# A change to a kernel

A Trainium2 kernel in Tile for eight cores. Each change is traced through the code before it is run; then its result is given, and at the end why.

## The inputs

From the reference program:

~~~python
kernel_name = 'mk_seq_preln_d1_jaxref_r8_865fb7'
~~~

The reference program's inputs, by name, type and shape, before any split over the cores:

~~~text
L0_attn_hidden_states: bfloat16 [8, 256, 256]
L0_attn_wq: bfloat16 [2048, 256]
L0_attn_wk: bfloat16 [512, 256]
L0_attn_wv: bfloat16 [512, 256]
L0_attn_wo: bfloat16 [256, 2048]
L0_attn_wq_s: bfloat16 [2048, 256]
L0_attn_wk_s: bfloat16 [512, 256]
L0_attn_wv_s: bfloat16 [512, 256]
L0_attn_wo_s: bfloat16 [256, 2048]
L0_ffn_gate_kernel: bfloat16 [256, 8]
L0_ffn_w0_kernel: bfloat16 [8, 256, 512]
L0_ffn_w1_kernel: bfloat16 [8, 256, 512]
L0_ffn_wo_kernel: bfloat16 [8, 512, 256]
~~~

## The kernel

This version passes the check below.

~~~python
import numpy as np
import ml_dtypes
from concourse import bass, mybir
from concourse.libnrt import PhysicalAddress, get_dma_mask_from_physical, logical_to_physical_core_id
F32 = mybir.dt.float32
BF = mybir.dt.bfloat16
AF = mybir.ActivationFunctionType
ALU = mybir.AluOpType
MESH = ("core_a", "core_b", "hbm")
SLOTS = 64
def input_shard_spec():
    return {"L0_attn_hidden_states": (MESH, None, None)}
def _consts():
    inv = 1.0 / 500000.0 ** (np.arange(0, 64, 2, dtype=np.float64) / 64)
    ang = np.arange(256, dtype=np.float64)[None, :] * inv[:, None]
    cos = np.tile(np.cos(ang), (4, 1))
    sin = np.tile(np.sin(ang), (4, 1))
    mask = np.where(np.arange(128)[:, None] > np.arange(128)[None, :], -1e30, 0.0)
    tri = np.triu(np.ones((128, 128)))
    slot = np.tile(np.arange(1, SLOTS + 1, dtype=np.float64), (128, 1))
    return np.concatenate([cos, cos, -sin, sin, np.eye(128), mask, mask, mask, mask, tri, slot], axis=1).astype(ml_dtypes.bfloat16)
def _address(arm, rank):
    logical = arm.logical - arm.logical % 8 + rank
    return PhysicalAddress.from_phys(logical_to_physical_core_id(logical, arm.node_id_4) % 128, node_id=arm.node_id_4)
def kernel(tc, ins, outs):
    nc = tc.nc
    x_d = ins["L0_attn_hidden_states"]
    out_d = outs[0]
    cst_d = nc.inline_tensor(_consts(), name="rope_ident")
    groups = [list(range(8))]
    from contextlib import ExitStack
    with ExitStack() as ctx:
        cp = ctx.enter_context(tc.sbuf_pool(name="cp", bufs=1))
        wp = ctx.enter_context(tc.sbuf_pool(name="wp", bufs=1))
        sm = ctx.enter_context(tc.sbuf_pool(name="sm", bufs=2))
        x_sb = cp.tile([128, 2, 256], BF, name="x_sb")
        nc.sync.dma_start(out=x_sb[:], in_=x_d[0].rearrange("(q p) c -> p q c", p=128))
        idt = cp.tile([128, 640], BF, name="idt")
        nc.scalar.dma_start(out=idt[:], in_=cst_d[:, 1024:1664])
        ident = idt[:, 0:128]
        cst = cp.tile([128, 1024], BF, name="cst")
        coscos = cst[:, 0:512].rearrange("p (a b) -> p a b", a=2)
        sinsin = cst[:, 512:1024].rearrange("p (a b) -> p a b", a=2)
        nc.scalar.preload_act_table(AF.Exp)
        wk_n = wp.tile([128, 4, 256], BF, name="wk_n")
        wq_n = [wp.tile([128, 4, 256], BF, name=f"wq_n{b}") for b in range(2)]
        wq_v = ins["L0_attn_wq"][:, :].rearrange("(n b p) c -> n p b c", p=128, n=4)
        nc.scalar.dma_start(out=wk_n[:], in_=ins["L0_attn_wk"][:, :].rearrange("(b p) c -> p b c", p=128))
        for b in range(2):
            nc.scalar.dma_start(out=wq_n[b][:], in_=wq_v[b])
        nc.scalar.dma_start(out=cst[:], in_=cst_d[:, 0:1024])
        wq_p = wp.tile([128, 2048], BF, name="wq_p")
        wq_g = ins["L0_attn_wq"][1024:2048, :].rearrange("(i jh d) c -> i d jh c", i=4, d=32)
        for i in range(4):
            nc.sync.dma_start(out=wq_p[32 * i:32 * i + 32, :].rearrange("p (a c) -> p a c", c=256), in_=wq_g[i])
        wqT = wp.tile([128, 2, 1024], BF, name="wqT")
        wqT1 = wp.tile([128, 16, 128], BF, name="wqT1")
        wvT = wp.tile([128, 2, 512], BF, name="wvT")
        woT = wp.tile([128, 16, 256], BF, name="woT")
        nc.sync.dma_start_transpose(out=wvT[:], in_=ins["L0_attn_wv"][:, :])
        nc.sync.dma_start_transpose(out=wqT1[:], in_=wq_p[:])
        nc.sync.dma_start_transpose(out=woT[:], in_=ins["L0_attn_wo"][:, :])
        gk = cp.tile([128, 2, 8], BF, name="gk")
        nc.sync.dma_start(out=gk[:], in_=ins["L0_ffn_gate_kernel"][:, :].rearrange("(k p) e -> p k e", p=128))
        dsp = cp.tile([128, 128 + SLOTS], BF, name="dsp")
        nc.sync.dma_start(out=dsp[:], in_=cst_d[:, 1664:1792 + SLOTS])
        w0, w1, wo = [], [], []
        for e in range(8):
            for lst, nm, k in ((w0, "w0", 2), (w1, "w1", 2), (wo, "wo", 4)):
                t = wp.tile([128, k, 1024 // k], BF, name=f"{nm}_{e}")
                nc.sync.dma_start(out=t[:], in_=ins[f"L0_ffn_{nm}_kernel"][e].rearrange("(k p) m -> p k m", p=128))
                lst.append(t)
        nhalf = cp.tile([128, 1], F32, name="nhalf")
        nc.gpsimd.memset(nhalf[:], -0.5)
        v_sb = cp.tile([128, 2, 8, 65], BF, name="v_sb")
        nc.gpsimd.memset(v_sb[:, :, :, 64:65], 1.0)
        def stats(src, q):
            st = sm.tile([128, 6], F32, name="st", tag="st", bufs=4)
            nc.vector.bn_stats(out=st[:], in_=src[:, q, :])
            return spread_of(st)
        def spread_of(st):
            mv = sm.tile([128, 2], F32, name="mv", tag="mv", bufs=4)
            rs = sm.tile([128, 1], F32, name="rs", tag="rs", bufs=4)
            nc.vector.bn_aggr(out=mv[:], in_=st[:])
            nc.vector.tensor_scalar(out=rs[:], in0=mv[:, 1:2], scalar1=1e-5, scalar2=None, op0=ALU.add)
            nc.gpsimd.tensor_tensor(out=rs[:], in0=rs[:], in1=nhalf[:], op=ALU.pow)
            return mv, rs
        def scale(dst, src, q, mv, rs):
            return nc.vector.tensor_scalar(out=dst[:, q, :], in0=src[:, q, :], scalar1=mv[:, 0:1], scalar2=rs[:, 0:1],
                                           op0=ALU.subtract, op1=ALU.mult)
        xn = cp.tile([128, 2, 256], BF, name="xn")
        for q in range(2):
            xn_ins = scale(xn, x_sb, q, *stats(x_sb, q))
        xnT = cp.tile([128, 2, 256], BF, name="xnT")
        wkT = wp.tile([128, 2, 1024 // 2], BF, name="wkT")
        kR = cp.tile([128, 2, 2, 256], BF, name="kR")
        qR = cp.tile([128, 8, 2, 256], BF, name="qR")
        o_sb = cp.tile([128, 2, 2048], BF, name="o_sb")
        oT = cp.tile([128, 2, 16, 128], BF, name="oT")
        x1 = cp.tile([128, 2, 256], F32, name="x1")
        rl_all = cp.tile([128, 16, 4, 1], F32, name="rl_all")
        ones = cp.tile([128, 1], BF, name="ones")
        nc.vector.memset(ones[:], 1.0)
        with tc.psum_pool(name="psA", bufs=2, reuse_waits="tile") as ps, tc.manual_schedule(engines={mybir.EngineType.PE, mybir.EngineType.Pool}):
            turn = [0]
            def mtile(dt, shape):
                if turn[0] is not None:
                    turn[0] += 1
                    if turn[0] % 2 == 0:
                        return ps.tile(shape, dt, name="ma", tag="a%d" % (turn[0] // 2 % 2), bufs=1)
                return ps.tile(shape, dt, name="m", tag="m", bufs=2)
            def w_transpose(src):
                m = mtile(BF, [128, 2, 512])
                for cc in range(2):
                    for b in range(4):
                        nc.tensor.transpose(m[:, cc, b * 128:(b + 1) * 128], src[:, b, cc * 128:(cc + 1) * 128], ident)
                return m
            def x_transpose():
                m = mtile(BF, [128, 2, 256])
                for q in range(2):
                    for cc in range(2):
                        nc.tensor.transpose(m[:, cc, q * 128:(q + 1) * 128], xn[:, q, cc * 128:(cc + 1) * 128], ident)
                nc.vector.tensor_copy(out=xnT[:], in_=m[:])
            rope_n = [0]
            def rope(m, dst):
                raw = sm.tile([128, 2, 256], BF, name="raw", tag="raw", bufs=4)
                t1 = sm.tile([128, 2, 256], BF, name="t1", tag="t1", bufs=4)
                t2 = sm.tile([128, 2, 256], BF, name="t2", tag="t2", bufs=4)
                nc.scalar.copy(out=raw[:], in_=m[:])
                nc.vector.tensor_tensor(out=t1[:], in0=raw[:], in1=coscos, op=ALU.mult)
                nc.vector.tensor_tensor(out=t2[:], in0=raw[:, ::-1, :], in1=sinsin, op=ALU.mult)
                rope_n[0] += 1
                eng = nc.gpsimd if 4 <= rope_n[0] <= 8 else nc.vector
                eng.tensor_tensor(out=dst, in0=t1[:], in1=t2[:], op=ALU.add)
            def proj(stat):
                m = mtile(F32, [128, 2, 256])
                for h in range(2):
                    for cc in range(2):
                        nc.tensor.matmul(m[:, h, :], lhsT=stat(h, cc), rhs=xnT[:, cc, :],
                                         start=cc == 0, stop=cc == 1)
                return m
            def wk_block():
                m = w_transpose(wk_n)
                for cc in range(2):
                    for G in range(2):
                        nc.scalar.copy(
                            out=wkT[:, cc, G * 256:(G + 1) * 256].rearrange("p (h i d) -> p i h d", h=2, i=4),
                            in_=m[:, cc, G * 256:(G + 1) * 256].rearrange("p (i h d) -> p i h d", i=4, h=2))
            def wq_block(b):
                m = w_transpose(wq_n[b])
                for cc in range(2):
                    dst = wqT[:, cc, :].rearrange("p (jh i d) -> p i jh d", jh=8, i=4)[:, 2 * b:2 * b + 2]
                    src = m[:, cc, :].rearrange("p (i jh d) -> p i jh d", i=2, jh=8)
                    if cc == 0:
                        nc.scalar.copy(out=dst, in_=src)
                    else:
                        nc.vector.tensor_copy(out=dst, in_=src)
            def q_tile(t):
                def stat(h, cc):
                    if t < 4:
                        c0 = t * 256 + h * 128
                        return wqT[:, cc, c0:c0 + 128]
                    return wqT1[:, (t - 4) * 4 + h * 2 + cc, :]
                rope(proj(stat), qR[:, t])
            def k_tile(G):
                rope(proj(lambda h, cc: wkT[:, cc, G * 256 + h * 128:G * 256 + h * 128 + 128]), kR[:, G])
            def v_proj(kt):
                m = mtile(F32, [128, 512])
                for cc in range(2):
                    nc.tensor.matmul(m[:], lhsT=xnT[:, cc, kt * 128:(kt + 1) * 128], rhs=wvT[:, cc, :],
                                     start=cc == 0, stop=cc == 1)
                nc.scalar.copy(out=v_sb[:, kt, :, 0:64], in_=m[:].rearrange("p (g d) -> p g d", g=8))
            def scores(u):
                G, cols = u
                n = len(cols) * 128
                P = sm.tile([128, 4, 512], BF, name="P", tag="P", bufs=3)
                sp = [ps.tile([128, 2, 512], F32, name="s", tag="s", bufs=2) for _ in range(2)]
                c = 0
                while c < len(cols):
                    t, qt, kt = cols[c]
                    w = 2 if cols[c + 1:c + 2] == [(t, qt + 1, kt)] else 1
                    for h in range(2):
                        for i in range(4):
                            r = slice(32 * i, 32 * i + 32)
                            nc.tensor.matmul(sp[i // 2][:, i % 2, c * 128:(c + w) * 128],
                                             lhsT=kR[r, G, h, kt * 128:(kt + 1) * 128],
                                             rhs=qR[r, t, h, qt * 128:(qt + w) * 128],
                                             start=h == 0 and c == 0, stop=False)
                    c += w
                diag = [c for c, (t, qt, kt) in enumerate(cols) if qt == kt]
                runs = [(0, 4)] if len(diag) == 4 else [(c, 1) for c in diag]
                for i in range(4):
                    for c, w in runs:
                        nc.tensor.matmul(sp[i // 2][:, i % 2, c * 128:(c + w) * 128], lhsT=ident,
                                         rhs=idt[:, 128:128 + w * 128], start=False, stop=c == runs[-1][0])
                for pr in range(2):
                    last_exp[0] = nc.scalar.activation(out=P[:, 2 * pr:2 * pr + 2, 0:n], in_=sp[pr][:, :, 0:n],
                                                       func=AF.Exp, scale=0.125)
                return u, P
            def attend(uP):
                (G, cols), P = uP
                for t, qt in sorted({(t, qt) for t, qt, kt in cols}):
                    o = mtile(F32, [128, 4, 65])
                    for i in range(4):
                        for kt in range(qt + 1):
                            c = cols.index((t, qt, kt)) * 128
                            nc.tensor.matmul(o[:, i, :], lhsT=P[:, i, c:c + 128], rhs=v_sb[:, kt, 4 * G + i, :],
                                             start=kt == 0, stop=kt == qt)
                    rl = rl_all[:, t * 2 + qt]
                    nc.vector.reciprocal(out=rl, in_=o[:, :, 64:65])
                    nc.vector.tensor_tensor(out=o_sb[:, qt, :].rearrange("p (g j d) -> p j g d", g=8, j=4)[:, t % 4, 4 * G:4 * G + 4, :],
                                            in0=o[:, :, 0:64], in1=rl.broadcast_to([128, 4, 64]), op=ALU.mult)
            def chunks(G, jp):
                return [(4 * G + i) * 2 + jp for i in range(4)]
            def o_transpose(G, pairs, dve=False):
                m = mtile(BF, [128, 8, 128])
                for x, (jp, qt) in enumerate(pairs):
                    for k, n in enumerate(chunks(G, jp)):
                        nc.tensor.transpose(m[:, x * 4 + k, :], o_sb[:, qt, n * 128:(n + 1) * 128], ident)
                for x, (jp, qt) in enumerate(pairs):
                    dst = oT[:, qt].rearrange("p (g jp) k -> p jp g k", jp=2)[:, jp, 4 * G:4 * G + 4, :]
                    (nc.scalar.copy if x and not dve else nc.vector.tensor_copy)(out=dst, in_=m[:, x * 4:x * 4 + 4])
            proj_out = {}
            def out_proj(qt, n0=0, n1=16):
                if n0 == 0:
                    proj_out[qt] = mtile(F32, [128, 256])
                for n in range(n0, n1):
                    nc.tensor.matmul(proj_out[qt][:], lhsT=oT[:, qt, n, :], rhs=woT[:, n, :], start=n == 0, stop=n == 15)
            def residual(qt):
                nc.vector.tensor_tensor(out=x1[:, qt, :], in0=proj_out[qt][:], in1=x_sb[:, qt, :], op=ALU.add)
            def moments(q):
                st = sm.tile([128, 6], F32, name="st", tag="st", bufs=4)
                nc.vector.bn_stats(out=st[:], in_=x1[:, q, :])
                return st
            def center(q, st):
                mv, rs = spread_of(st)
                nc.vector.tensor_scalar(out=xf[:, q, :], in0=x1[:, q, :], scalar1=mv[:, 0:1], scalar2=None, op0=ALU.subtract)
                return rs
            def high(q, rs):
                nc.vector.tensor_scalar(out=xh[:, q, :], in0=xf[:, q, :], scalar1=rs[:, 0:1], scalar2=None, op0=ALU.mult)
            def low(q, rs):
                nc.vector.scalar_tensor_tensor(out=xl[:, q, :], in0=xf[:, q, :], scalar=rs[:, 0:1], in1=xh[:, q, :],
                                               op0=ALU.mult, op1=ALU.subtract)
            halves = {}
            def x_tr_pe(q, lo=False):
                halves[q, lo] = m = mtile(BF, [128, 2, 128])
                for cc in range(2):
                    nc.tensor.transpose(m[:, cc, :], (xl if lo else xh)[:, q, cc * 128:(cc + 1) * 128], ident)
            def x_tr_out(q, lo=False):
                (nc.scalar.copy if lo else nc.vector.tensor_copy)(out=(xlT if lo else xhT)[:, q], in_=halves[q, lo][:])
            def x_tr(q, lo=False):
                x_tr_pe(q, lo)
                x_tr_out(q, lo)
            def spin(n):
                for k in range(n):
                    nc.tensor.matmul(warm[:, k % 2, :], lhsT=junk[:, 0:128], rhs=junk[:], start=True, stop=True)
            def logits(q):
                m = mtile(F32, [128, 8])
                for n in range(4):
                    nc.tensor.matmul(m[:], lhsT=(xhT, xlT)[n // 2][:, q, n % 2, :], rhs=gk[:, n % 2, :], start=n == 0, stop=n == 3)
                return m
            def top2(m):
                top = sm.tile([128, 8], F32, name="top")
                nc.vector.max(out=top[:], in_=m[:])
                return top
            def select(q, m, top):
                nc.vector.tensor_scalar(out=sel[:, q, :], in0=m[:], scalar1=top[:, 1:2], scalar2=None, op0=ALU.is_ge)
            def keep(m):
                lg = sm.tile([128, 8], F32, name="lg")
                nc.vector.tensor_copy(out=lg[:], in_=m[:])
                return lg
            th = cp.tile([128, 2, 2], F32, name="th")
            def lead(q, top):
                nc.vector.tensor_tensor(out=th[:, q, 0:1], in0=top[:, 0:1], in1=top[:, 1:2], op=ALU.subtract)
                nc.scalar.activation(out=th[:, q, 0:1], in_=th[:, q, 0:1], func=AF.Tanh, scale=0.5)
            def weights(args, gathered=True):
                c1 = sm.tile([128, 2, 8], F32, name="c1")
                for q, lg, top in args:
                    nc.vector.tensor_scalar(out=th[:, q, 1:2], in0=th[:, q, 0:1], scalar1=-0.5, scalar2=0.5, op0=ALU.mult, op1=ALU.add)
                    nc.vector.tensor_scalar(out=c1[:, q, :], in0=lg[:], scalar1=top[:, 0:1], scalar2=th[:, q, 0:1],
                                            op0=ALU.is_equal, op1=ALU.mult)
                for q, lg, top in args:
                    nc.vector.tensor_scalar(out=comb[:, q, :], in0=lg[:], scalar1=top[:, 1:2], scalar2=th[:, q, 1:2],
                                            op0=ALU.is_ge, op1=ALU.mult)
                for q, lg, top in args:
                    nc.vector.tensor_tensor(out=comb[:, q, :], in0=comb[:, q, :], in1=c1[:, q, :], op=ALU.add)
                    if gathered:
                        nc.gpsimd.tensor_tensor(
                            out=Wm[:, q].rearrange("p (a b) k -> p a b k", b=2),
                            in0=Pm[:, q].rearrange("p (a b) k -> p a b k", b=2),
                            in1=pairs(comb[:, q, :], q).unsqueeze(3).broadcast_to([128, 4, 2, SLOTS]), op=ALU.mult)
            def pairs(v, q):
                v = v.rearrange("p (a b) -> p a b", b=2)
                return v[:, :, ::-1] if q else v
            def count(q):
                m = mtile(F32, [128, 8])
                nc.tensor.matmul(m[:], lhsT=dsp[:, 0:128], rhs=sel[:, q, :], start=True, stop=True)
                return m
            def number(q, m):
                nc.vector.tensor_tensor(out=pos[:, q, :], in0=m[:], in1=sel[:, q, :], op=ALU.mult)
            def place(q):
                nc.vector.tensor_tensor(
                    out=Pm[:, q].rearrange("p (a b) k -> p a b k", b=2),
                    in0=dsp[:, 128:128 + SLOTS].unsqueeze(1).unsqueeze(1).broadcast_to([128, 4, 2, SLOTS]),
                    in1=pairs(pos[:, q, :], q).unsqueeze(3).broadcast_to([128, 4, 2, SLOTS]), op=ALU.is_equal)
            def gather(q):
                m = [mtile(F32, [128, 4, 2, SLOTS]) for _ in range(2)] if q else None
                if q == 0:
                    m2 = htile()
                    m = [m2[:, cc, :].rearrange("p (a b k) -> p a b k", a=4, b=2) for cc in range(2)]
                for cc in range(2):
                    nc.tensor.matmul(m[cc][:, :, :, :].rearrange("p a b k -> p (a b k)"), lhsT=xh[:, q, cc * 128:(cc + 1) * 128],
                                     rhs=Pm[:, q].rearrange("p e k -> p (e k)"), start=True, stop=True)
                for a in range(0, 4, 2 if q else 4):
                    b = a + 2 if q else 4
                    for cc in range(2):
                        dst = xg[:, cc].rearrange("p (a b) s k -> p a (b s) k", b=2)
                        dst = dst[:, :, 2:0:-1, :] if q else dst[:, :, 0::3, :]
                        (nc.vector.tensor_copy if q and cc else nc.scalar.copy)(out=dst[:, a:b], in_=m[cc][:, a:b])
            def unplace(q):
                m = mtile(BF, [128, 4, 128])
                for a in range(4):
                    nc.tensor.transpose(m[:, a, :], Wm[:, q, 2 * a:2 * a + 2, :].rearrange("p b k -> p (b k)"), ident)
                nc.vector.tensor_copy(out=WT[:, q], in_=m[:, 0:3])
                for b in range(2):
                    r = slice(b * 64, b * 64 + 64)
                    nc.vector.tensor_copy(out=WL[r, q, b ^ q, :], in_=m[r, 3, :])
            def up(q, e):
                return q, e, act(up_cols(htile(), e, lambda cc: xhT[:, q, cc, :], 0, 128))
            def htile():
                return ps.tile([128, 2, 512], F32, name="h", tag="s", bufs=2)
            def up_cols(h, e, rhs, c0, c1):
                for n, w_ in enumerate((w0, w1)):
                    for mc in range(4):
                        for cc in range(2):
                            nc.tensor.matmul(h[:, n, mc * 128 + c0:mc * 128 + c1], lhsT=w_[e][:, cc, mc * 128:(mc + 1) * 128],
                                             rhs=rhs(cc), start=cc == 0, stop=cc == 1)
                return h
            def slots(e, s0, s1):
                return lambda cc: xg[:, cc, e, s0:s1].rearrange("p s k -> p (s k)")
            def act(h, parts=1):
                sl = sm.tile([128, 512], BF, name="sl", tag="sl", bufs=3)
                it = sm.tile([128, 4, 128], BF, name="it", tag="it", bufs=3)
                nc.scalar.activation(out=sl[:], in_=h[:, 0, :], func=AF.Silu)
                w = 512 // parts
                for c in range(0, 512, w):
                    nc.vector.tensor_tensor(out=it[:].rearrange("p a b -> p (a b)")[:, c:c + w], in0=h[:, 1, c:c + w], in1=sl[:, c:c + w],
                                            op=ALU.mult)
                return it
            def up_half(e, q):
                b = (e & 1) ^ q
                h = early[e] if e in early else early.setdefault(e, htile())
                up_cols(h, e, slots(e, b, b + 1), b * 64, b * 64 + 64)
            def up_g(e):
                if e in early:
                    up_half(e, 1)
                    return e, act(early[e])
                return e, act(up_cols(htile(), e, slots(e, 0, 2), 0, 128), 2 if e == 7 else 1)
            pair_y = {}
            def down_g(e, it):
                y = mtile(F32, [128, 256])
                for k in range(4):
                    nc.tensor.matmul(y[:], lhsT=it[:, k, :], rhs=wo[e][:, k, :], start=k == 0, stop=k == 3)
                a, b = divmod(e, 2)
                if b == 0 or a == 3:
                    pair_y[e if a == 3 else a] = [sm.tile([128, 256], BF, name="ys", tag="ys", bufs=6) for _ in range(1 if a == 3 else 2)]
                if a == 3:
                    nc.scalar.copy(out=pair_y[e][0][:], in_=y[:])
                else:
                    nc.scalar.copy(out=pair_y[a][b][0:64, :], in_=y[0:64, :])
                    nc.scalar.copy(out=pair_y[a][1 - b][64:128, :], in_=y[64:128, :])
            def spread(acc, a):
                for q in range(2):
                    nc.tensor.matmul(acc[q][:], lhsT=WT[:, q, a, :] if a < 3 else WL[:, q, a - 6, :],
                                     rhs=pair_y[a][q if a < 3 else 0][:], start=False, stop=a == 7)
            def terms(q):
                nc.scalar.copy(out=xa[:, q, :], in_=x1[:, q, :])
                nc.gpsimd.tensor_tensor(out=xb[:, q, :], in0=x1[:, q, :], in1=xa[:, q, :], op=ALU.subtract)
            def down(q, e, it):
                y = mtile(F32, [128, 256])
                for k in range(4):
                    nc.tensor.matmul(y[:], lhsT=it[:, k, :], rhs=wo[e][:, k, :], start=k == 0, stop=k == 3)
                nc.vector.scalar_tensor_tensor(out=(ob if e == 7 else x2)[:, q, :], in0=y[:], scalar=comb[:, q, e:e + 1],
                                               in1=(x2 if e else x1)[:, q, :], op0=ALU.mult, op1=ALU.add)
            def checks():
                nc.vector.tensor_reduce(out=lim[:, 2:3], in_=pos[:], axis=mybir.AxisListType.XY, op=ALU.max)
                nc.vector.tensor_scalar(out=bad[:, 2:3], in0=lim[:, 2:3], scalar1=float(SLOTS), scalar2=None, op0=ALU.is_gt)
                nc.vector.tensor_tensor(out=bad[:, 1:2], in0=bad[:, 0:1], in1=bad[:, 2:3], op=ALU.add)
            def checks_sum():
                m = mtile(F32, [1, 2])
                nc.tensor.matmul(m[:], lhsT=ones[:], rhs=bad[:, 0:2], start=True, stop=True)
                nc.vector.tensor_copy(out=cnt[:], in_=m[:])
            def check_rows():
                flat = rl_all[:].rearrange("p a b c -> p (a b c)")
                nc.vector.tensor_reduce(out=lim[:, 0:1], in_=flat, axis=mybir.AxisListType.X, op=ALU.min)
                nc.vector.tensor_reduce(out=lim[:, 1:2], in_=flat, axis=mybir.AxisListType.X, op=ALU.max)
                nc.vector.tensor_scalar(out=bad[:, 2:3], in0=lim[:, 0:1], scalar1=1e-30, scalar2=None, op0=ALU.is_lt)
                nc.vector.tensor_scalar(out=bad[:, 1:2], in0=lim[:, 1:2], scalar1=1e30, scalar2=None, op0=ALU.is_gt)
                nc.vector.tensor_tensor(out=bad[:, 0:1], in0=bad[:, 2:3], in1=bad[:, 1:2], op=ALU.add)
            def safe_attention():
                for t in range(8):
                    G = t // 4
                    for i in range(4):
                        r = slice(32 * i, 32 * i + 32)
                        c0 = ((4 * G + i) * 4 + t % 4) * 64
                        for qt in range(2):
                            nk = (qt + 1) * 128
                            S = mtile(F32, [128, 256])
                            for h in range(2):
                                nc.tensor.matmul(S[:, 0:nk], lhsT=qR[r, t, h, qt * 128:(qt + 1) * 128], rhs=kR[r, G, h, 0:nk],
                                                 start=h == 0, stop=False)
                            nc.tensor.matmul(S[:, qt * 128:nk], lhsT=idt[:, 128:256], rhs=ident, start=False, stop=True)
                            mx = sm.tile([128, 2], F32, name="mx")
                            nc.vector.tensor_reduce(out=mx[:, 0:1], in_=S[:, 0:nk], axis=mybir.AxisListType.X, op=ALU.max)
                            nc.vector.tensor_scalar(out=mx[:, 1:2], in0=mx[:, 0:1], scalar1=-0.125, scalar2=None, op0=ALU.mult)
                            Ps = sm.tile([128, 2, 128], BF, name="Ps")
                            nc.scalar.activation(out=Ps[:, 0:qt + 1, :].rearrange("p a b -> p (a b)"), in_=S[:, 0:nk], func=AF.Exp,
                                                 bias=mx[:, 1:2], scale=0.125)
                            pm = mtile(BF, [128, 2, 128])
                            pT = sm.tile([128, 2, 128], BF, name="pT")
                            for kt in range(qt + 1):
                                nc.tensor.transpose(pm[:, kt, :], Ps[:, kt, :], ident)
                            nc.vector.tensor_copy(out=pT[:, 0:qt + 1, :], in_=pm[:, 0:qt + 1, :])
                            o = mtile(F32, [128, 65])
                            for kt in range(qt + 1):
                                nc.tensor.matmul(o[:], lhsT=pT[:, kt, :], rhs=v_sb[:, kt, 4 * G + i, :], start=kt == 0, stop=kt == qt)
                            nc.vector.reciprocal(out=mx[:, 0:1], in_=o[:, 64:65])
                            nc.vector.tensor_scalar(out=o_sb[:, qt, c0:c0 + 64], in0=o[:, 0:64], scalar1=mx[:, 0:1], scalar2=None,
                                                    op0=ALU.mult)
                for qt in range(2):
                    for G in range(2):
                        o_transpose(G, [(0, qt), (1, qt)])
                    out_proj(qt)
                    residual(qt)
                    rs = center(qt, moments(qt))
                    high(qt, rs)
                    low(qt, rs)
                    x_tr(qt)
                    x_tr(qt, True)
                    m = logits(qt)
                    top = top2(m)
                    lead(qt, top)
                    weights([(qt, keep(m), top)], False)
            def dense_moe():
                for qt in range(2):
                    for e in range(8):
                        down(*up(qt, e))
            last_exp = [None]
            U = [(0, [(t, 0, 0), (t, 1, 0), (t, 1, 1)]) for t in range(4)]
            U.append((1, [(t, 0, 0) for t in range(4, 8)]))
            U += [(1, [(t, 1, kt) for t in (a, a + 1) for kt in range(2)]) for a in (4, 6)]
            xh = cp.tile([128, 2, 256], BF, name="xh")
            xf = cp.tile([128, 2, 256], F32, name="xf")
            xl = cp.tile([128, 2, 256], BF, name="xl")
            xhT = cp.tile([128, 2, 2, 128], BF, name="xhT")
            xlT = cp.tile([128, 2, 2, 128], BF, name="xlT")
            comb = cp.tile([128, 2, 8], F32, name="comb")
            lim = cp.tile([128, 3], F32, name="lim")
            bad = cp.tile([128, 4], BF, name="bad")
            cnt = cp.tile([1, 2], mybir.dt.int32, name="cnt")
            x2 = cp.tile([128, 2, 256], F32, name="x2")
            sel = cp.tile([128, 2, 8], BF, name="sel")
            pos = cp.tile([128, 2, 8], BF, name="pos")
            Pm = cp.tile([128, 2, 8, SLOTS], BF, name="Pm")
            Wm = cp.tile([128, 2, 8, SLOTS], BF, name="Wm")
            xg = cp.tile([128, 2, 8, 2, SLOTS], BF, name="xg")
            WT = cp.tile([128, 2, 3, 128], BF, name="WT")
            WL = cp.tile([128, 2, 2, 128], BF, name="WL")
            xa = cp.tile([128, 2, 256], BF, name="xa")
            xb = cp.tile([128, 2, 256], BF, name="xb")
            ob = cp.tile([128, 2, 256], BF, name="ob")
            every = [cp.tile([128, 7, 256], BF, name=f"every{q}") for q in range(2)]
            junk = cp.tile([128, 512], BF, name="junk")
            nc.vector.memset(junk[:], 0.0)
            jp = ps.tile([128, 2, 512], F32, name="jp", tag="s", bufs=2)
            for n in range(9):
                nc.tensor.matmul(jp[:, n % 2, :], lhsT=junk[:, 0:128], rhs=junk[:], start=True, stop=True)
            with tc.issue_after(xn_ins.ins):
                wk_block()
            x_transpose()
            wq_block(0)
            wq_block(1)
            k_tile(0)
            q_tile(0)
            q_tile(1)
            v_proj(0)
            v_proj(1)
            q_tile(2)
            p0 = scores(U[0])
            q_tile(3)
            p1 = scores(U[1])
            attend(p0)
            k_tile(1)
            q_tile(4)
            p2 = scores(U[2])
            attend(p1)
            q_tile(5)
            q_tile(6)
            q_tile(7)
            p3 = scores(U[3])
            attend(p2)
            o_transpose(0, [(0, 0), (0, 1)])
            p4 = scores(U[4])
            attend(p3)
            p5 = scores(U[5])
            o_transpose(0, [(1, 0), (1, 1)])
            attend(p4)
            p6 = scores(U[6])
            o_transpose(1, [(0, 0), (1, 0)], True)
            attend(p5)
            with tc.issue_after(last_exp[0].ins):
                nc.scalar.preload_act_table(AF.Silu)
                attend(p6)
                ET = mybir.EngineType
                early = {}
                with tc.manual_schedule(engines={ET.PE, ET.Pool, ET.DVE, ET.Activation}):
                    out_proj(0, 0, 8)
                    check_rows()
                    o_transpose(1, [(0, 1), (1, 1)])
                    out_proj(0, 8)
                    residual(0)
                    out_proj(1)
                    warm = ps.tile([128, 2, 512], F32, name="warm", tag="s", bufs=2)
                    r0 = center(0, moments(0))
                    terms(0)
                    high(0, r0)
                    residual(1)
                    x_tr_pe(0)
                    spin(3)
                    m1 = moments(1)
                    low(0, r0)
                    r1 = center(1, m1)
                    terms(1)
                    nc.gpsimd.memset(WL[:], 0.0)
                    x_tr_out(0)
                    x_tr(0, True)
                    spin(2)
                    l0 = logits(0)
                    spin(3)
                    t0 = top2(l0)
                    high(1, r1)
                    select(0, l0, t0)
                    low(1, r1)
                    g0 = keep(l0)
                    x_tr(1)
                    c0 = count(0)
                    spin(1)
                    x_tr(1, True)
                    number(0, c0)
                    place(0)
                    spin(2)
                    l1 = logits(1)
                    turn[0] = None
                    acc = [ps.tile([128, 256], F32, name=f"acc{q}", tag=f"a{q}", bufs=1) for q in range(2)]
                    for n, x_ in enumerate((xa, xb)):
                        for q in range(2):
                            nc.tensor.matmul(acc[q][:], lhsT=ident, rhs=x_[:, q, :], start=n == 0, stop=False)
                    t1 = top2(l1)
                    select(1, l1, t1)
                    gather(0)
                    c1 = count(1)
                    spin(2)
                    lead(0, t0)
                    g1 = keep(l1)
                    number(1, c1)
                    place(1)
                    lead(1, t1)
                    gather(1)
                    up_half(0, 0)
                    weights([(0, g0, t0), (1, g1, t1)])
                    hs = []
                    for e in range(8):
                        hs.append(up_g(e))
                        if e > 0:
                            down_g(*hs[e - 1])
                        if e == 1:
                            checks()
                        if e == 2:
                            unplace(0)
                        if e == 3:
                            unplace(1)
                            checks_sum()
                        if e in (4, 5, 7):
                            spread(acc, e - 4 if e < 6 else 2)
                        if e == 5:
                            engines = [ET.PE, ET.Activation, ET.DVE, ET.Pool]
                            n_redo = nc.values_load(cnt[0:1, 1:2], engines=engines, min_val=0, max_val=512)
                    spread(acc, 6)
                    down_g(*hs[7])
                    spread(acc, 7)
                    nc.vector.tensor_copy(out=ob[:, 0, :], in_=acc[0][:])
                    nc.scalar.copy(out=ob[:, 1, :], in_=acc[1][:])
                with tc.If(n_redo > 0, preferred_fallthrough_block=False):
                    n_unsafe = nc.values_load(cnt[0:1, 0:1], engines=engines, min_val=0, max_val=256)
                    with tc.If(n_unsafe > 0):
                        safe_attention()
                    dense_moe()
            with tc.collective(replica_groups=groups, shared_outs=[h[:] for h in every], sems=2) as cc:
                for arm in tc.SwitchCoreId([mybir.EngineType.Pool, mybir.EngineType.SP], n=128):
                    rank = arm.logical % 8
                    root = _address(arm, 0)
                    if rank:
                        for q in range(2):
                            cc.remote_dma(every[q][:, rank - 1, :], ob[:, q, :], remote_sem=cc.sems[q], pid=root.pnc,
                                          routing_id=root.rid, dma_engine_mask=get_dma_mask_from_physical(arm.pa.phys, root.phys))
                    else:
                        nc.sync.dma_start(out=out_d[0].rearrange("(q p) d -> p q d", p=128), in_=ob[:])
                        cc.wait_entry_barrier(synchronizes=[h[:] for h in every])
                        total = sum(get_dma_mask_from_physical(_address(arm, r).phys, arm.pa.phys).bit_count() for r in range(1, 8))
                        for q in range(2):
                            cc.wait_inc(cc.sems[q], total, acquire=[every[q][:]])
                            nc.sync.dma_start(out=out_d[1:8, q * 128:(q + 1) * 128, :].rearrange("r p d -> p r d"), in_=every[q][:])
~~~

## The check

Each version is built for the chip and then run in the instruction-level simulator with its race detector on. The run must end, and the outputs must be finite and agree with the reference within bounds. A version can fail by a data race, a semaphore race, a deadlock, NaN or inf, wrong values, a read of memory that it has not written, or a refusal by the build. The simulator fills memory that was never written with NaN and refuses most reads of bytes that still belong to an earlier tile. Tile gives a tile its slot at its first write; tiles of one tag take their slots in the order in which the code first writes them, while other ready work may be reordered; a deadlock over slots is found when the kernel is built.

## Change 1, to the kernel above

~~~diff
--- before.py
+++ after.py
@@ -53,6 +53,8 @@
         wq_g = ins["L0_attn_wq"][1024:2048, :].rearrange("(i jh d) c -> i d jh c", i=4, d=32)
         for i in range(4):
             nc.sync.dma_start(out=wq_p[32 * i:32 * i + 32, :].rearrange("p (a c) -> p a c", c=256), in_=wq_g[i])
+        gk = cp.tile([128, 2, 8], BF, name="gk")
+        nc.sync.dma_start(out=gk[:], in_=ins["L0_ffn_gate_kernel"][:, :].rearrange("(k p) e -> p k e", p=128))
         wqT = wp.tile([128, 2, 1024], BF, name="wqT")
         wqT1 = wp.tile([128, 16, 128], BF, name="wqT1")
         wvT = wp.tile([128, 2, 512], BF, name="wvT")
@@ -60,8 +62,6 @@
         nc.sync.dma_start_transpose(out=wvT[:], in_=ins["L0_attn_wv"][:, :])
         nc.sync.dma_start_transpose(out=wqT1[:], in_=wq_p[:])
         nc.sync.dma_start_transpose(out=woT[:], in_=ins["L0_attn_wo"][:, :])
-        gk = cp.tile([128, 2, 8], BF, name="gk")
-        nc.sync.dma_start(out=gk[:], in_=ins["L0_ffn_gate_kernel"][:, :].rearrange("(k p) e -> p k e", p=128))
         dsp = cp.tile([128, 128 + SLOTS], BF, name="dsp")
         nc.sync.dma_start(out=dsp[:], in_=cst_d[:, 1664:1792 + SLOTS])
         w0, w1, wo = [], [], []
@@ -226,38 +226,38 @@
                     proj_out[qt] = mtile(F32, [128, 256])
                 for n in range(n0, n1):
                     nc.tensor.matmul(proj_out[qt][:], lhsT=oT[:, qt, n, :], rhs=woT[:, n, :], start=n == 0, stop=n == 15)
+            gc = cp.tile([128, 2, 2, 8], BF, name="gc")
+            def gate_terms():
+                m = mtile(F32, [128, 8])
+                for cc in range(2):
+                    nc.tensor.matmul(m[:], lhsT=mean_w[:], rhs=gk[:, cc, :], start=cc == 0, stop=cc == 1)
+                gf = sm.tile([128, 2, 8], F32, name="gf")
+                nc.vector.tensor_tensor(out=gf[:], in0=gk[:], in1=m[:].unsqueeze(1).broadcast_to([128, 2, 8]), op=ALU.subtract)
+                nc.vector.tensor_copy(out=gc[:, 0], in_=gf[:])
+                nc.vector.tensor_tensor(out=gc[:, 1], in0=gf[:], in1=gc[:, 0], op=ALU.subtract)
             def residual(qt):
-                nc.vector.tensor_tensor(out=x1[:, qt, :], in0=proj_out[qt][:], in1=x_sb[:, qt, :], op=ALU.add)
-            def moments(q):
-                st = sm.tile([128, 6], F32, name="st", tag="st", bufs=4)
-                nc.vector.bn_stats(out=st[:], in_=x1[:, q, :])
-                return st
-            def center(q, st):
-                mv, rs = spread_of(st)
-                nc.vector.tensor_scalar(out=xf[:, q, :], in0=x1[:, q, :], scalar1=mv[:, 0:1], scalar2=None, op0=ALU.subtract)
+                for dst in (xa, x1):
+                    nc.vector.tensor_tensor(out=dst[:, qt, :], in0=proj_out[qt][:], in1=x_sb[:, qt, :], op=ALU.add)
+                nc.vector.tensor_tensor(out=xb[:, qt, :], in0=x1[:, qt, :], in1=xa[:, qt, :], op=ALU.subtract)
+            def normalize(q):
+                mv, rs = stats(x1, q)
+                nc.gpsimd.tensor_scalar(out=xh[:, q, :], in0=x1[:, q, :], scalar1=mv[:, 0:1], scalar2=rs[:, 0:1],
+                                        op0=ALU.subtract, op1=ALU.mult)
                 return rs
-            def high(q, rs):
-                nc.vector.tensor_scalar(out=xh[:, q, :], in0=xf[:, q, :], scalar1=rs[:, 0:1], scalar2=None, op0=ALU.mult)
-            def low(q, rs):
-                nc.vector.scalar_tensor_tensor(out=xl[:, q, :], in0=xf[:, q, :], scalar=rs[:, 0:1], in1=xh[:, q, :],
-                                               op0=ALU.mult, op1=ALU.subtract)
-            halves = {}
-            def x_tr_pe(q, lo=False):
-                halves[q, lo] = m = mtile(BF, [128, 2, 128])
+            def transposed(src, dst, q):
+                m = mtile(BF, [128, 2, 128])
                 for cc in range(2):
-                    nc.tensor.transpose(m[:, cc, :], (xl if lo else xh)[:, q, cc * 128:(cc + 1) * 128], ident)
-            def x_tr_out(q, lo=False):
-                (nc.scalar.copy if lo else nc.vector.tensor_copy)(out=(xlT if lo else xhT)[:, q], in_=halves[q, lo][:])
-            def x_tr(q, lo=False):
-                x_tr_pe(q, lo)
-                x_tr_out(q, lo)
+                    nc.tensor.transpose(m[:, cc, :], src[:, q, cc * 128:(cc + 1) * 128], ident)
+                nc.scalar.copy(out=dst[:, q], in_=m[:])
             def spin(n):
                 for k in range(n):
                     nc.tensor.matmul(warm[:, k % 2, :], lhsT=junk[:, 0:128], rhs=junk[:], start=True, stop=True)
             def logits(q):
                 m = mtile(F32, [128, 8])
-                for n in range(4):
-                    nc.tensor.matmul(m[:], lhsT=(xhT, xlT)[n // 2][:, q, n % 2, :], rhs=gk[:, n % 2, :], start=n == 0, stop=n == 3)
+                terms = [(xaT, 0), (xaT, 1), (xbT, 0)]
+                for n, (src, g) in enumerate(terms):
+                    for cc in range(2):
+                        nc.tensor.matmul(m[:], lhsT=src[:, q, cc, :], rhs=gc[:, g, cc, :], start=n == cc == 0, stop=n == 2 and cc == 1)
                 return m
             def top2(m):
                 top = sm.tile([128, 8], F32, name="top")
@@ -270,8 +270,9 @@
                 nc.vector.tensor_copy(out=lg[:], in_=m[:])
                 return lg
             th = cp.tile([128, 2, 2], F32, name="th")
-            def lead(q, top):
-                nc.vector.tensor_tensor(out=th[:, q, 0:1], in0=top[:, 0:1], in1=top[:, 1:2], op=ALU.subtract)
+            def lead(q, top, rs):
+                nc.vector.tensor_scalar(out=th[:, q, 0:1], in0=top[:, 0:1], scalar1=top[:, 1:2], scalar2=rs[:, 0:1],
+                                        op0=ALU.subtract, op1=ALU.mult)
                 nc.scalar.activation(out=th[:, q, 0:1], in_=th[:, q, 0:1], func=AF.Tanh, scale=0.5)
             def weights(args, gathered=True):
                 c1 = sm.tile([128, 2, 8], F32, name="c1")
@@ -373,9 +374,6 @@
                 for q in range(2):
                     nc.tensor.matmul(acc[q][:], lhsT=WT[:, q, a, :] if a < 3 else WL[:, q, a - 6, :],
                                      rhs=pair_y[a][q if a < 3 else 0][:], start=False, stop=a == 7)
-            def terms(q):
-                nc.scalar.copy(out=xa[:, q, :], in_=x1[:, q, :])
-                nc.gpsimd.tensor_tensor(out=xb[:, q, :], in0=x1[:, q, :], in1=xa[:, q, :], op=ALU.subtract)
             def down(q, e, it):
                 y = mtile(F32, [128, 256])
                 for k in range(4):
@@ -432,17 +430,16 @@
                         o_transpose(G, [(0, qt), (1, qt)])
                     out_proj(qt)
                     residual(qt)
-                    rs = center(qt, moments(qt))
-                    high(qt, rs)
-                    low(qt, rs)
-                    x_tr(qt)
-                    x_tr(qt, True)
+                    rs = normalize(qt)
+                    transposed(xa, xaT, qt)
+                    transposed(xb, xbT, qt)
                     m = logits(qt)
                     top = top2(m)
-                    lead(qt, top)
+                    lead(qt, top, rs)
                     weights([(qt, keep(m), top)], False)
             def dense_moe():
                 for qt in range(2):
+                    transposed(xh, xhT, qt)
                     for e in range(8):
                         down(*up(qt, e))
             last_exp = [None]
@@ -450,10 +447,11 @@
             U.append((1, [(t, 0, 0) for t in range(4, 8)]))
             U += [(1, [(t, 1, kt) for t in (a, a + 1) for kt in range(2)]) for a in (4, 6)]
             xh = cp.tile([128, 2, 256], BF, name="xh")
-            xf = cp.tile([128, 2, 256], F32, name="xf")
-            xl = cp.tile([128, 2, 256], BF, name="xl")
             xhT = cp.tile([128, 2, 2, 128], BF, name="xhT")
-            xlT = cp.tile([128, 2, 2, 128], BF, name="xlT")
+            xaT = cp.tile([128, 2, 2, 128], BF, name="xaT")
+            xbT = cp.tile([128, 2, 2, 128], BF, name="xbT")
+            mean_w = cp.tile([128, 128], BF, name="mean_w")
+            nc.gpsimd.memset(mean_w[:], 1.0 / 256)
             comb = cp.tile([128, 2, 8], F32, name="comb")
             lim = cp.tile([128, 3], F32, name="lim")
             bad = cp.tile([128, 4], BF, name="bad")
@@ -505,6 +503,7 @@
             p5 = scores(U[5])
             o_transpose(0, [(1, 0), (1, 1)])
             attend(p4)
+            gate_terms()
             p6 = scores(U[6])
             o_transpose(1, [(0, 0), (1, 0)], True)
             attend(p5)
@@ -521,35 +520,25 @@
                     residual(0)
                     out_proj(1)
                     warm = ps.tile([128, 2, 512], F32, name="warm", tag="s", bufs=2)
-                    r0 = center(0, moments(0))
-                    terms(0)
-                    high(0, r0)
+                    r0 = normalize(0)
+                    transposed(xa, xaT, 0)
+                    transposed(xb, xbT, 0)
+                    spin(2)
                     residual(1)
-                    x_tr_pe(0)
-                    spin(3)
-                    m1 = moments(1)
-                    low(0, r0)
-                    r1 = center(1, m1)
-                    terms(1)
+                    transposed(xa, xaT, 1)
+                    l0 = logits(0)
+                    t0 = top2(l0)
+                    select(0, l0, t0)
+                    spin(1)
+                    transposed(xb, xbT, 1)
+                    c0 = count(0)
+                    spin(2)
+                    r1 = normalize(1)
                     nc.gpsimd.memset(WL[:], 0.0)
-                    x_tr_out(0)
-                    x_tr(0, True)
-                    spin(2)
-                    l0 = logits(0)
-                    spin(3)
-                    t0 = top2(l0)
-                    high(1, r1)
-                    select(0, l0, t0)
-                    low(1, r1)
+                    number(0, c0)
+                    l1 = logits(1)
                     g0 = keep(l0)
-                    x_tr(1)
-                    c0 = count(0)
-                    spin(1)
-                    x_tr(1, True)
-                    number(0, c0)
-                    place(0)
-                    spin(2)
-                    l1 = logits(1)
+                    lead(0, t0, r0)
                     turn[0] = None
                     acc = [ps.tile([128, 256], F32, name=f"acc{q}", tag=f"a{q}", bufs=1) for q in range(2)]
                     for n, x_ in enumerate((xa, xb)):
@@ -557,20 +546,22 @@
                             nc.tensor.matmul(acc[q][:], lhsT=ident, rhs=x_[:, q, :], start=n == 0, stop=False)
                     t1 = top2(l1)
                     select(1, l1, t1)
+                    c1 = count(1)
+                    place(0)
+                    spin(2)
                     gather(0)
-                    c1 = count(1)
-                    spin(2)
-                    lead(0, t0)
-                    g1 = keep(l1)
                     number(1, c1)
                     place(1)
-                    lead(1, t1)
+                    g1 = keep(l1)
+                    lead(1, t1, r1)
                     gather(1)
                     up_half(0, 0)
                     weights([(0, g0, t0), (1, g1, t1)])
                     hs = []
                     for e in range(8):
                         hs.append(up_g(e))
+                        if e == 4:
+                            checks_sum()
                         if e > 0:
                             down_g(*hs[e - 1])
                         if e == 1:
@@ -579,7 +570,6 @@
                             unplace(0)
                         if e == 3:
                             unplace(1)
-                            checks_sum()
                         if e in (4, 5, 7):
                             spread(acc, e - 4 if e < 6 else 2)
                         if e == 5:
~~~

### Trace

1. Hunks in order.
- The `gk` load moves ahead of the transposing loads on the sync queue.
- `gc` and `gate_terms` are new: one `mtile(F32, [128, 8])`, plus `gf`.
- `residual` now writes `xa`, `x1` and `xb` on the vector engine. `moments`, `center`, `high`, `low`, `terms` and the `x_tr` family go; `normalize` and `transposed` come in.
- `logits` uses six matmuls over `xaT`, `xbT` and `gc`.
- `lead` takes `rs`.
- `safe_attention` and `dense_moe` follow suit.
- `xf`, `xl` and `xlT` go; `xaT`, `xbT` and `mean_w` arrive.
- `gate_terms()` is called between `attend(p4)` and `scores(U[6])`.
- The router section is reordered, changing which `mtile` calls come before `turn[0] = None` and moving `keep(l1)` to after `place(1)`.
- `checks_sum()` moves to e == 4, ahead of `down_g`.

2. Arithmetic of the gate. `mean_w` holds 1/256, exact in bf16. The two matmuls over `cc` sum 2 × 128 rows, so every output partition holds the column mean of `gk`. `gf` is the centred gate, and `gc[:, 0]` and `gc[:, 1]` are its high and low parts. Since x·(g − mean g) = (x − mean x)·g, the new logits differ from the old only by the positive factor `rs`, so top-2 order holds. `lead` restores the factor with `op1=ALU.mult` by `rs`. `is_equal` and `is_ge` compare `lg` with `top`, both unscaled. The formulas agree.

3. Are the new operands legal? `gf` takes `gk` from SBUF and `m` from PSUM, a single PSUM input, on the vector engine. `normalize` runs on GpSimd with `x1`, `mv` and `rs`, all SBUF. `transposed` copies PSUM to SBUF on the scalar engine. The chained `start=n == cc == 0` is true only for n = 0, cc = 0, and stop is true only at n = 2, cc = 1. Nothing here is refused by a printed rule.

4. Who writes each new name first? `gc` is written by `gate_terms`, long before `logits(0)`. `mean_w` is memset before that call. `xa` and `xb` are written by `residual(q)` before `transposed(xa, xaT, q)`. `xhT` is now read only in `up`, after the `transposed(xh, xhT, qt)` added to `dense_moe`; `xh` comes from `normalize`. The reads are covered.

5. `mtile` chooses a tag from a running count: odd turns give tag `m` (bufs 2), even turns give `a%d` with `turn // 2 % 2` (bufs 1). An added call shifts parity for everything after it. Where does each tile land? Counting calls:
- `wk_block` 1, `x_transpose` 2, `wq_block` 3–4, `k_tile(0)` 5, `q_tile(0)`, `q_tile(1)` 6–7, `v_proj` 8–9, `q_tile(2)` 10, `q_tile(3)` 11.
- `attend(p0)` 12–13 (pairs (0,0) and (0,1)), `k_tile(1)` 14, `q_tile(4)` 15, `attend(p1)` 16–17, `q_tile(5..7)` 18–20, `attend(p2)` 21–22, `o_transpose` 23, `attend(p3)` 24–25, `o_transpose` 26.
- `attend(p4)` has t = 4..7 with qt = 0: 27–30.
- `gate_terms` 31, new.
- `o_transpose` 32, `attend(p5)` 33–34, `attend(p6)` 35–36.
- `out_proj(0)` 37, `o_transpose` 38, `out_proj(1)` 39.
- `transposed(xa, xaT, 0)` 40, `transposed(xb, xbT, 0)` 41, `transposed(xa, xaT, 1)` 42, `logits(0)` 43, `transposed(xb, xbT, 1)` 44, `count(0)` 45, `logits(1)` 46.

`scores` and `warm` use tag `s` and do not count.

6. Tags of the tail. 43 is `m`; 44 gives 22 % 2 = 0, so `a0`; 45 is `m`; 46 gives 23 % 2 = 1, so `a1`. Thus `l1` sits in the only slot of tag `a1`. As a check on the count, the earlier code has `out_proj(0)` at 36, `o_transpose` 37, `out_proj(1)` 38, then 39 to 44 for two transposes, `l0`, a transpose, `c0` and a transpose, and `l1` at 45, tag `m`. The parity of `l1` has changed.

7. Reuse before `l1`. Tile 41 takes the `m` slot of 37, released by `residual(0)`. 42 takes `a1` from 38, copied out by then. 43 takes the slot of 39, released by `residual(1)`, which precedes it on the vector queue. 44 takes `a0` from 40; 45 takes 41; 46 takes 42. All those readers are issued earlier and need nothing later. No cycle up to here.

8. Next come `turn[0] = None` and the accumulators:
`acc = [ps.tile([128, 256], F32, name=f"acc{q}", tag=f"a{q}", bufs=1) for q in range(2)]`.
The first matmul for q = 0 writes `acc[0]` in `a0`. The previous tile there is 44, whose reader is a scalar copy already issued, so it proceeds. The second writes `acc[1]` in `a1`. The previous tile there is 46, `l1`, so this matmul must wait for every reader of `l1`: `top2(l1)`, `select(1, l1, t1)` and `keep(l1)`.

9. Can those readers finish while the tensor engine stands at `acc[1]`? The inner `tc.manual_schedule(engines={ET.PE, ET.Pool, ET.DVE, ET.Activation})` keeps both queues in code order. On the vector queue: `top2(l1)`, `select(1, l1, t1)`, `place(0)`, then `number(1, c1)`, `place(1)`, and only then `g1 = keep(l1)`. `number(1, c1)` reads `m` from `count(1)`, a matmul issued after the four accumulator matmuls on the tensor queue.

So the `acc[1]` matmul waits for `keep(l1)`; `keep(l1)` stands behind `number(1, c1)`; that waits for the `count(1)` matmul; and that stands behind the `acc[1]` matmul. The cycle closes.

10. Could reordering break it? `keep` is written as `nc.vector.tensor_copy`, so its engine is fixed, and neither tensor nor vector work may move inside this block. The slot cannot go elsewhere either: tag `a1` has `bufs=1`. The cycle depends on neither data nor timing.

11. Remaining places, briefly. `warm` shares tag `s` with `htile()`. The last `spin(2)` comes before `gather(0)`, so its slot frees for `up_half(0, 0)`. `checks_sum()` at e == 4 follows `checks()` at e == 1 and precedes the `values_load` at e == 5. Both are in order.

12. Weighing: the arithmetic, operands and first writes close. The added `mtile` in `gate_terms` moves `l1` from tag `m` to `a1`, where `acc[1]` needs the slot while `keep(l1)` lies behind work the tensor engine has yet to issue. It is a cycle over slots on every schedule, to be found when the kernel is built. The forecast is a deadlock.

Verdict before the run: it deadlocks (chance of passing: 3 in 100).

### Result

The version deadlocked.

~~~text
concourse.bass_interp.DeadlockException: Deadlock detected!
Tile acc1_976 (needed by I-978, InstMatmult from kernel.py::546) is waiting for a slot of tag 'a1' of pool 'psA' (bufs=1); all of that tag's slots are held by ma_964.
If the tiles on a line above must be live at the same time, raise bufs= for their tag or give some of them another tag.
Core 0, ins I-979, InstMatmult from kernel.py::546 deadlocked waiting for instruction I-978, InstMatmult from kernel.py::546 to start in instruction I-979
Core 0, ins I-980, InstMatmult from kernel.py::546 deadlocked waiting for instruction I-978, InstMatmult from kernel.py::546 to start in instruction I-980
Core 0, ins I-985, InstMatmult from kernel.py::298 deadlocked waiting for instruction I-980, InstMatmult from kernel.py::546 to start in instruction I-985
Core 0, ins I-987, InstMatmult from kernel.py::254 deadlocked waiting for instruction I-985, InstMatmult from kernel.py::298 to start in instruction I-987
Core 0, ins I-988, InstMatmult from kernel.py::254 deadlocked waiting for instruction I-987, InstMatmult from kernel.py::254 to start in instruction I-988
Core 0, ins I-990, InstMatmult from kernel.py::313 deadlocked waiting for instruction I-988, InstMatmult from kernel.py::254 to start in instruction I-990
Core 0, ins I-991, InstMatmult from kernel.py::313 deadlocked waiting for instruction I-990, InstMatmult from kernel.py::313 to start in instruction I-991
Core 0, ins I-992, InstTensorCopy from kernel.py::320 deadlocked waiting for instruction I-991, InstMatmult from kernel.py::313 to complete in instruction I-992
Core 0, ins I-992, InstTensorCopy from kernel.py::320 deadlocked waiting for instruction I-990, InstMatmult from kernels/t
~~~

## Trying a fix

Steps 8 and 9 found this: `acc1_976` is `acc[1]`, its first matmul is I-978 at line 546, and `ma_964` is `l1` in tag `a1`. I-985 at line 298 is the `count(1)` matmul held behind it. `keep(l1)` must precede `number(1, c1)`.

~~~diff
--- before.py
+++ after.py
@@ -547,4 +547,5 @@
                     t1 = top2(l1)
                     select(1, l1, t1)
+                    g1 = keep(l1)
                     c1 = count(1)
                     place(0)
@@ -553,5 +554,4 @@
                     number(1, c1)
                     place(1)
-                    g1 = keep(l1)
                     lead(1, t1, r1)
                     gather(1)
~~~

All three readers of `l1` now stand on the vector queue before `number(1, c1)` and need only work issued before `acc[1]`, so its slot is freed. No tile or byte is added, and `lg` still has two live tiles for two slots. Later `m` tiles wait only for earlier readers. What remains is a fault that the build's deadlock hid, such as rounding of the new gate terms; that seems unlikely. Chance of passing: 87 in 100.

The patched version passed the check.

The pass confirms that reading `l1` out before `number(1, c1)` frees the slot; the patched version was not run on a chip. It cures the fault and gives up only the change's placing of `g1 = keep(l1)` after `place(1)`. The cause's "must precede" is too strong: issuing the accumulator matmuls after `count(1)` would also break the cycle in the code, though that was not run.

## Why change 1 failed

A tile placed in an occupied slot waits, at its first write, for the last reader of the tile before it. With `bufs=1` there is no second slot, and `tc.manual_schedule` keeps both queues in code order. Before the change `l1` was call 45 of `mtile`, in tag `m`, so `acc[1]` did not wait for it; and `keep(l1)` came before `number(1, c1)`. The change altered both, and the cycle needs both.

On a chip. The build stops while the instructions are being ordered, so no program exists and nothing reaches a chip.

The trace in hindsight. The forecast of a deadlock was right. Step 9 decided it, on the count of steps 5 and 6; recounting all 46 calls gives the same tags.

Step 2 is false in "differ from the old only by the positive factor `rs`": `terms = [(xaT, 0), (xaT, 1), (xbT, 0)]` gives three of four products, so `xbT` times `gc[:, 1]` is left out, and the roundings differ too. The patched version keeps these lines, and its pass settles that the values stay within the check's bounds for its inputs.

Some smaller phrases are wrong or loose and change nothing. In step 1 the router section makes seven `mtile` calls before `turn[0] = None` in both versions, 39 to 45 and 40 to 46; what changes there is their order and the tiles transposed, and the only call added before `turn[0] = None` is the one in `gate_terms`. In step 5 "for everything after it" holds only up to `turn[0] = None`, after which every `mtile` call takes tag `m`. In step 3 only the last operation of `normalize` and the `pow` inside `stats` run on GpSimd; the rest of `stats` is vector work. In step 7 tile 43 is written by `logits(0)` on the tensor engine, so `residual(1)` precedes it in the code, not "on the vector queue".

The failing run showed the slot holder and the blocked tensor queue. The vector half of the cycle was read from the code, and the patched version, which moves only `g1 = keep(l1)`, bears it out.

To carry over. When a change adds, removes or moves a tile in a scheme that picks tags by a running count, recount the tags of all later tiles. For each reused slot, and most of all where `bufs=1`, check that no reader of the old tile, in fixed engine order, waits on work queued behind the new tile's first write.
